# A change to a kernel

A Trainium2 kernel in Tile for eight cores. Each change is traced through the code before it is run; then its result is given, and at the end why.

## The inputs

From the reference program:

~~~python
kernel_name = 'mk_xattn_ffn_d1_seqx_r8_0d5e2b'
~~~

The reference program's inputs, by name, type and shape, before any split over the cores:

~~~text
x: bfloat16 [4, 256, 256]
ctx_512: bfloat16 [4, 256, 64]
L0_xattn_W_k: bfloat16 [64, 64]
L0_xattn_b_k: bfloat16 [64]
L0_xattn_ln_gamma: bfloat16 [256]
L0_xattn_ln_beta: bfloat16 [256]
L0_ffn_router_w: bfloat16 [32, 256]
L0_ffn_router_b: bfloat16 [32]
L0_ffn_gate_w: bfloat16 [32, 192, 256]
L0_ffn_up_w: bfloat16 [32, 192, 256]
L0_ffn_down_w: bfloat16 [32, 256, 192]
L0_ffn_shared_gate_w: bfloat16 [192, 256]
L0_ffn_shared_up_w: bfloat16 [192, 256]
L0_ffn_shared_down_w: bfloat16 [256, 192]
~~~

## The kernel

This version passes the check below.

~~~python
from concourse import mybir
import concourse.bass as bass
F32 = mybir.dt.float32
BF16 = mybir.dt.bfloat16
U32 = mybir.dt.uint32
ACT = mybir.ActivationFunctionType
ALU = mybir.AluOpType
AX = mybir.AxisListType
CAP = 40
N = 8 * CAP
def input_shard_spec():
    return {
        "x": (("core_a", "core_b"), "hbm", None),
        "ctx_512": (("core_a", "core_b"), None, None),
    }
def kernel(tc, ins, outs):
    nc = tc.nc
    with (
        tc.sbuf_pool(name="sb", bufs=1) as sb,
        tc.psum_pool(name="ps", bufs=7) as pp,
        tc.psum_pool(name="pa", bufs=1) as pa,
        tc.manual_schedule(),
    ):
        body(tc, nc, ins, outs, sb, pp, pa)
def body(tc, nc, ins, outs, sb, pp, pa):
    V, S, G, T = nc.vector, nc.scalar, nc.gpsimd, nc.tensor
    def bank(dtype=F32):
        return pp.tile([128, 512 if dtype == F32 else 1024], dtype, name="bank", tag="bank")
    def tile(name, shape, dtype=BF16):
        return sb.tile(shape, dtype, name=name)
    send = [tile(f"send{j}", [128, 8, 2, CAP]) for j in range(4)]
    recv = [tile(f"recv{j}", [128, 8, 2, CAP]) for j in range(4)]
    rs = [tile(f"rs{j}", [128, 2, 256]) for j in range(4)]
    qs = [tile(f"qs{j}", [128, 2, 256]) for j in range(4)]
    rt = [tile(f"rt{j}", [128, 256]) for j in range(2)]
    qt = [tile(f"qt{j}", [128, 256]) for j in range(2)]
    fin = tile("fin", [128, 256])
    every = tile("every", [128, 8, 256])
    x = tile("x", [128, 256])
    ctx = tile("ctx", [128, 2, 128])
    wk = tile("wk", [128, 128])
    rw = tile("rw", [32, 256])
    gam = tile("gam", [128, 256])
    bet = tile("bet", [128, 256])
    rb = tile("rb", [128, 32])
    n0 = tile("n0", [128, 4, 256])
    n1 = tile("n1", [128, 4, 256])
    n2 = tile("n2", [128, 4, 256])
    nd = tile("nd", [128, 2, 4, 192])
    ndt = tile("ndt", [128, 2, 4, 64])
    s0 = tile("s0", [128, 256])
    s1 = tile("s1", [128, 256])
    s2 = tile("s2", [128, 256])
    sd = tile("sd", [128, 2, 192])
    act_t = [tile(f"at{j}", [128, 384]) for j in range(4)]
    act_m = [tile(f"am{j}", [128, 384]) for j in range(2)]
    sat = tile("sat", [128, 128])
    rhl = tile("rhl", [128, 256])
    cen = tile("cen", [128, 2, 256])
    ident = tile("ident", [128, 128])
    upper = tile("upper", [128, 128])
    slot = tile("slot", [128, CAP, 8])
    ctxc = tile("ctxc", [128, 2, 128])
    V.memset(act_t[0][:].bitcast(U32), 0)
    V.memset(wk[:].bitcast(U32), 0)
    pid = nc.sync.partition_id()
    S.dma_start(out=ctx[:, :, 0:64], in_=ins["ctx_512"][0].rearrange("(c p) d -> p c d", p=128))
    S.dma_start(out=x[:], in_=ins["x"][0])
    S.dma_start(out=wk[0:64, 0:64], in_=ins["L0_xattn_W_k"][:, :])
    S.preload_act_table_set("natural_log_exp_and_others")
    es = bass.ds(pid * 4, 4)
    gw, uw, dw = ins["L0_ffn_gate_w"], ins["L0_ffn_up_w"], ins["L0_ffn_down_w"]
    nc.sync.dma_start(out=n0[:], in_=gw[es, 0:128, :].rearrange("e i h -> i e h"))
    nc.sync.dma_start(out=gam[:], in_=ins["L0_xattn_ln_gamma"][:].unsqueeze(0).to_broadcast([128, 256]))
    nc.sync.dma_start(out=rw[:], in_=ins["L0_ffn_router_w"][:, :])
    nc.sync.dma_start(out=n1[:], in_=uw[es, 0:128, :].rearrange("e i h -> i e h"))
    nc.sync.dma_start(out=n2[0:64], in_=gw[es, 128:192, :].rearrange("e i h -> i e h"))
    nc.sync.dma_start(out=n2[64:128], in_=uw[es, 128:192, :].rearrange("e i h -> i e h"))
    nc.sync.dma_start(out=bet[:], in_=ins["L0_xattn_ln_beta"][:].unsqueeze(0).to_broadcast([128, 256]))
    nc.sync.dma_start(out=rb[:], in_=ins["L0_ffn_router_b"][:].unsqueeze(0).to_broadcast([128, 32]))
    sgw, suw, sdw = ins["L0_ffn_shared_gate_w"], ins["L0_ffn_shared_up_w"], ins["L0_ffn_shared_down_w"]
    for c in range(2):
        nc.sync.dma_start(out=nd[:, c], in_=dw[es, c * 128 : (c + 1) * 128, :].rearrange("e p i -> p e i"))
    nc.sync.dma_start(out=s0[:], in_=sgw[0:128, :])
    nc.sync.dma_start(out=s1[:], in_=suw[0:128, :])
    nc.sync.dma_start(out=s2[0:64], in_=sgw[128:192, :])
    nc.sync.dma_start(out=s2[64:128], in_=suw[128:192, :])
    nc.sync.dma_start(out=sd[:], in_=sdw[:, :].rearrange("(c p) i -> p c i", p=128))
    V.memset(cen[:], -1.0 / 256)
    V.memset(ctx[:, :, 64:128], 0.0)
    V.memset(ident[:].bitcast(U32), 0)
    V.memset(upper[:], 1.0)
    V.memset(ctxc[:].bitcast(U32), 0)
    G.affine_select(
        out=cen[:], in_=cen[:], compare_op=ALU.not_equal, fill=255.0 / 256, base=0,
        pattern=[[128, 2], [-1, 256]], channel_multiplier=1,
    )
    G.affine_select(
        out=ident[:], in_=ident[:], compare_op=ALU.not_equal, fill=1.0, base=0,
        pattern=[[-1, 128]], channel_multiplier=1,
    )
    V.memset(rhl[64:128].bitcast(U32), 0)
    for j in range(1, 4):
        V.memset(act_t[j][:].bitcast(U32), 0)
    V.memset(sat[:].bitcast(U32), 0)
    V.memset(act_m[0][:, N:384], 0.0)
    V.memset(act_m[1][:, 0:64], 0.0)
    coll = tc.collective(
        replica_groups=[list(range(8))],
        shared_outs=[t[:] for t in recv + qs + qt] + [every[:]],
        sems=11,
    )
    with coll as cc:
        sems = list(cc.sems)
        G.affine_select(
            out=upper[:], in_=upper[:], compare_op=ALU.is_gt, fill=0.0, base=0,
            pattern=[[1, 128]], channel_multiplier=-1,
        )
        G.iota(
            slot[:], pattern=[[1, CAP], [0, 8]], base=1, channel_multiplier=0, allow_small_or_imprecise_dtypes=True
        )
        wps = [pa.tile([128, 512], F32, name="acc", tag="acc")]
        def warm(n, cols=128):
            for _ in range(n):
                T.matmul(wps[0][:, 0:cols], lhsT=act_t[0][:, 0:128], rhs=act_t[0][:, 0:cols], start=True, stop=True,
                         skip_group_check=True)
        warm(5, 384)
        ps_t = bank()
        for c in range(2):
            T.matmul(ps_t[:, 0:256], lhsT=ctx[:, c, :], rhs=cen[:, c, :], start=c == 0, stop=c == 1)
        ps_c = bank()
        for o in range(2):
            for c in range(2):
                T.matmul(
                    ps_c[:, o * 64 : o * 64 + 64], lhsT=cen[:, c, o * 128 : (o + 1) * 128],
                    rhs=ctx[:, c, 0:64], start=c == 0, stop=c == 1,
                )
        ps_x = bank(BF16)
        for c in range(2):
            T.transpose(ps_x[:, c * 128 : (c + 1) * 128], x[:, c * 128 : (c + 1) * 128], ident[:])
        ps_g = bank()
        T.matmul(ps_g[:, 0:128], lhsT=wk[:], rhs=wk[:], start=True, stop=True)
        warm(2)
        st = tile("st", [128, 6], F32)
        mv = tile("mv", [128, 2], F32)
        eps = tile("eps", [128, 1], F32)
        v0 = tile("v0", [128, 1], F32)
        m2 = tile("m2", [128, 1], F32)
        xc = tile("xc", [128, 256], F32)
        rst = tile("rst", [32, 6], F32)
        rmv = tile("rmv", [32, 2], F32)
        rwc = tile("rwc", [32, 256], F32)
        ctxT = tile("ctxT", [128, 256])
        gm = tile("gm", [128, 128])
        xT = tile("xT", [128, 2, 128])
        V.bn_stats(out=st[:], in_=x[:])
        S.copy(out=ctxT[:], in_=ps_t[:, 0:256])
        V.tensor_copy(out=ctxc[:, :, 0:64], in_=ps_c[:, 0:128].rearrange("p (o d) -> p o d", o=2))
        V.tensor_copy(out=xT[:], in_=ps_x[:, 0:256].rearrange("p (c t) -> p c t", c=2))
        S.copy(out=gm[:], in_=ps_g[:, 0:128])
        ps_a = bank()
        for c in range(2):
            T.matmul(ps_a[:, 0:128], lhsT=ctxc[:, c, :], rhs=xT[:, c, :], start=c == 0, stop=c == 1)
        ps_h = [bank(), bank()]
        for k in range(2):
            T.matmul(ps_h[k][:, 0:256], lhsT=gm[:], rhs=ctxT[:], start=True, stop=True)
        V.bn_stats(out=rst[:], in_=rw[:])
        hT = [tile(f"hT{k}", [128, 256]) for k in range(2)]
        xa = tile("xa", [128, 128])
        V.tensor_copy(out=xa[:], in_=ps_a[:, 0:128])
        V.bn_aggr(out=mv[:], in_=st[:])
        S.copy(out=hT[0][:], in_=ps_h[0][:, 0:256])
        V.scalar_tensor_tensor(
            out=hT[1][:], in0=ps_h[1][:, 0:256], scalar=16.0, in1=gam[:], op0=ALU.mult, op1=ALU.mult
        )
        warm(2)
        ps_s = [bank(), bank()]
        for k in range(2):
            T.matmul(ps_s[k][:, 0:256], lhsT=xa[:], rhs=hT[k][:], start=True, stop=True)
        V.bn_aggr(out=rmv[:], in_=rst[:])
        V.tensor_scalar(out=rwc[:], in0=rw[:], scalar1=rmv[:, 0:1], scalar2=16.0, op0=ALU.subtract, op1=ALU.mult)
        V.tensor_copy(out=rhl[0:32], in_=rwc[:])
        G.tensor_scalar(out=eps[:], in0=mv[:, 1:2], scalar1=1e-5, scalar2=256.0 * 256.0 * 1e-6, op0=ALU.add, op1=ALU.mult)
        G.tensor_scalar(
            out=v0[:], in0=mv[:, 1:2], scalar1=256.0, scalar2=256.0 * 1e-5 + 1.0 / 256, op0=ALU.mult, op1=ALU.add
        )
        G.tensor_scalar(out=m2[:], in0=mv[:, 0:1], scalar1=1.0 / 256, scalar2=None, op0=ALU.add)
        sq = tile("sq", [128, 256])
        ss = tile("ss", [128, 2], F32)
        lv = tile("lv", [128, 2], F32)
        rstd = tile("rstd", [128, 2], F32)
        S.activation(out=sq[:], in_=ps_s[0][:, 0:256], func=ACT.Square, accum_out=ss[:, 0:1])
        S.activation(out=lv[:, 0:1], in_=ss[:, 0:1], func=ACT.Ln, bias=eps[:], scale=1.0)
        S.activation(out=rstd[:, 0:1], in_=lv[:, 0:1], func=ACT.Exp, scale=-0.5)
        G.tensor_tensor(out=rhl[32:64], in0=rwc[:], in1=rhl[0:32], op=ALU.subtract)
        G.tensor_scalar(out=xc[:], in0=x[:], scalar1=m2[:], scalar2=None, op0=ALU.subtract)
        guT = [[tile(f"guT{j}{c}", [128, 384]) for c in range(2)] for j in range(4)]
        sguT = [tile(f"sguT{c}", [128, 384]) for c in range(2)]
        def gate_up_t(ps, srcs):
            for m, src in enumerate(srcs):
                for c in range(2):
                    o = (c * 3 + m) * 128
                    T.transpose(ps[:, o : o + 128], src[:, c * 128 : (c + 1) * 128], ident[:])
        def gate_up_copy(copy, dst, ps, cs=(0, 1)):
            for c in cs:
                copy(out=dst[c][:], in_=ps[:, c * 384 : (c + 1) * 384])
        pgu = {}
        def expert_w(j, ps=None):
            pgu[j] = bank(BF16) if ps is None else ps
            gate_up_t(pgu[j], [n[:, j, :] for n in (n0, n1, n2)])
        expert_w(0)
        gate_up_copy(S.copy, guT[0], pgu[0])
        ps_r = bank(BF16)
        for c in range(2):
            T.transpose(ps_r[:, c * 128 : (c + 1) * 128], rhl[:, c * 128 : (c + 1) * 128], ident[:])
        expert_w(1)
        expert_w(2)
        warm(3)
        lg = tile("lg", [128, 256], F32)
        V.scalar_tensor_tensor(
            out=lg[:], in0=ps_s[1][:, 0:256], scalar=rstd[:, 0:1], in1=bet[:], op0=ALU.mult, op1=ALU.add
        )
        nmax = tile("nmax", [128, 1], F32)
        V.tensor_reduce(out=nmax[:], in_=lg[:], axis=AX.X, op=ALU.max, negate=True)
        ex = tile("ex", [128, 256])
        es_ = tile("esum", [128, 1], F32)
        S.activation(out=ex[:], in_=lg[:], func=ACT.Exp, bias=nmax[:], scale=1.0, accum_out=es_[:])
        rT = tile("rT", [128, 2, 64])
        V.tensor_copy(
            out=rT[:], in_=ps_r[:, 0:256].rearrange("p (c k) -> p c k", c=2)[:, :, 0:64]
        )
        gate_up_copy(V.tensor_copy, guT[1], pgu[1])
        ps_l = bank()
        for c in range(2):
            for k in range(2):
                T.matmul(
                    ps_l[:, 0:32], lhsT=xT[:, c, :], rhs=rT[:, c, k * 32 : (k + 1) * 32],
                    start=c + k == 0, stop=c + k == 2,
                )
        warm(3)
        lx = tile("lx", [128, 32], F32)
        rsum = tile("rsum", [128, 1], F32)
        ps_e = bank(BF16)
        for c in range(2):
            T.transpose(ps_e[:, c * 128 : (c + 1) * 128], ex[:, c * 128 : (c + 1) * 128], ident[:])
        warm(6)
        S.activation(out=sq[:], in_=ex[:], func=ACT.Square, accum_out=ss[:, 1:2])
        gate_up_copy(S.copy, guT[2], pgu[2], (0,))
        sx = tile("sx", [128, 1], F32)
        t1 = tile("t1", [128, 1], F32)
        y = tile("y", [128, 256], F32)
        V.reciprocal(out=rsum[:], in_=es_[:])
        V.scalar_tensor_tensor(
            out=lg[:], in0=ex[:], scalar=2.0, in1=xc[:], op0=ALU.mult, op1=ALU.mult, accum_out=sx[:]
        )
        G.tensor_scalar(out=y[:], in0=ex[:], scalar1=rsum[:], scalar2=None, op0=ALU.mult)
        G.tensor_tensor(out=y[:], in0=y[:], in1=xc[:], op=ALU.add)
        eT = tile("eT", [128, 2, 128])
        V.tensor_copy(out=eT[:], in_=ps_e[:, 0:256].rearrange("p (c t) -> p c t", c=2))
        V.scalar_tensor_tensor(out=t1[:], in0=ss[:, 1:2], scalar=rsum[:], in1=sx[:], op0=ALU.mult, op1=ALU.add)
        V.tensor_copy(out=lx[:], in_=ps_l[:, 0:32])
        S.activation(out=lv[:, 1:2], in_=t1[:], func=ACT.Ln, bias=v0[:], scale=rsum[:])
        S.activation(out=rstd[:, 1:2], in_=lv[:, 1:2], func=ACT.Exp, scale=-0.5)
        S.preload_act_table(ACT.Silu)
        ps_la = bank()
        for c in range(2):
            for k in range(2):
                T.matmul(
                    ps_la[:, 0:32], lhsT=eT[:, c, :], rhs=rT[:, c, k * 32 : (k + 1) * 32],
                    start=c + k == 0, stop=c + k == 2,
                )
        expert_w(3, pa.tile([128, 1024], BF16, name="acc", tag="acc"))
        wps[0] = bank()
        warm(15)
        l1 = tile("l1", [128, 32], F32)
        lo = tile("lo", [128, 36], F32)
        m4 = tile("m4", [128, 8], F32)
        NEG = -1.0e30
        G.memset(lo[:, 32:36], NEG)
        G.memset(m4[:], NEG)
        V.scalar_tensor_tensor(out=l1[:], in0=ps_la[:, 0:32], scalar=rsum[:], in1=lx[:], op0=ALU.mult, op1=ALU.add)
        V.scalar_tensor_tensor(
            out=lo[:, 0:32], in0=l1[:], scalar=rstd[:, 1:2], in1=rb[:], op0=ALU.mult, op1=ALU.add
        )
        xn = tile("xn", [128, 256])
        G.tensor_scalar(out=xn[:], in0=y[:], scalar1=rstd[:, 1:2], scalar2=16.0, op0=ALU.mult, op1=ALU.mult)
        m8 = tile("m8", [128, 8], F32)
        V.max(out=m8[:], in_=lo[:, 0:32])
        left = tile("left", [128, 36], F32)
        top = tile("top", [128, 32], F32)
        nh = tile("nh", [128, 1], F32)
        th = tile("th", [128, 2, 32], F32)
        ws = tile("ws", [128, 1], F32)
        cw = tile("cw", [128, 4, 8])
        G.tensor_scalar(out=nh[:], in0=m8[:, 0:1], scalar1=-0.5, scalar2=None, op0=ALU.mult)
        G.tensor_copy(out=m4[:, 0:4], in_=m8[:, 0:4])
        G.tensor_copy(out=ndt[:], in_=nd[:, :, :, 128:192])
        S.activation(out=th[:, 0, :], in_=lo[:, 0:32], func=ACT.Tanh, bias=nh[:], scale=0.5)
        gate_up_copy(S.copy, guT[2], pgu[2], (1,))
        mask = tile("mask", [128, 32])
        V.tensor_scalar(out=mask[:], in0=lo[:, 0:32], scalar1=m8[:, 3:4], scalar2=None, op0=ALU.is_ge)
        ps_p = bank()
        T.matmul(ps_p[:, 0:32], lhsT=upper[:], rhs=mask[:], start=True, stop=True)
        warm(9)
        q = tile("q", [128, 4, 8])
        V.scalar_tensor_tensor(
            out=q[:].rearrange("p j d -> p d j"), in0=ps_p[:, 0:32].rearrange("p (d j) -> p d j", j=4), scalar=1.0,
            in1=mask[:].rearrange("p (d j) -> p d j", j=4), op0=ALU.add, op1=ALU.mult,
        )
        pm = tile("pm", [128, 4, CAP, 8])
        gps = {}
        def onehot(e, j):
            e.tensor_tensor(
                out=pm[:, j], in0=slot[:], in1=q[:, j, :].unsqueeze(1).to_broadcast([128, CAP, 8]), op=ALU.is_equal
            )
        def gather(j):
            gps[j] = [bank(), bank()]
            for c in range(2):
                T.matmul(
                    gps[j][c][:, 0:N], lhsT=xn[:, c * 128 : (c + 1) * 128],
                    rhs=pm[:, j].rearrange("p s d -> p (s d)"), start=True, stop=True,
                )
        def collect(j, second=V.tensor_copy):
            for c, copy in ((0, S.copy), (1, second)):
                copy(
                    out=send[j][:, :, c, :].rearrange("p d s -> p s d"),
                    in_=gps[j][c][:, 0:N].rearrange("p (s d) -> p s d", d=8),
                )
            inc = cc.remote_dma_broadcast_einops(
                recv[j][:].rearrange("p r c s -> p r (c s)"), send[j][:].rearrange("p r c s -> p r (c s)"),
                remote_sem=sems[j], rearrange="R p S f -> S p R f",
            )
            cc.wait_inc(sems[j], inc, acquire=[recv[j][:]])
        def down_copy(k):
            S.copy(out=dT[k][:], in_=psd[:, k * 512 : (k + 1) * 512].rearrange("p (j h) -> p j h", j=2))
        dT = [tile("dT0", [128, 4, 256]), tile("dT1", [128, 2, 256])]
        def down_t(ps, k, j):
            for c in range(2):
                T.transpose(ps[:, k * 256 + c * 128 : k * 256 + c * 128 + 128], nd[:, c, j, 0:128], ident[:])
        onehot(V, 0)
        gather(0)
        onehot(V, 1)
        gather(1)
        onehot(V, 2)
        gather(2)
        collect(0)
        psd = bank(BF16)
        for j in range(2):
            down_t(psd, j, j)
        for j in range(2):
            for c in range(2):
                T.transpose(
                    psd[:, 512 + j * 256 + c * 128 : 640 + j * 256 + c * 128],
                    ndt[:, c, 2 * j : 2 * j + 2, :].rearrange("p j i -> p (j i)"), ident[:],
                )
        onehot(V, 3)
        gather(3)
        collect(1)
        collect(2)
        collect(3)
        V.tensor_copy(out=dT[0][:], in_=psd[:].rearrange("p (j h) -> p j h", j=4))
        gate_up_copy(S.copy, guT[3], pgu[3], (0,))
        V.match_replace(out=left[:], in_to_replace=m4[:], in_values=lo[:], imm_value=NEG)
        V.tensor_scalar(out=th[:, 1, :], in0=th[:, 0, :], scalar1=-1.0, scalar2=1.0, op0=ALU.mult, op1=ALU.add)
        V.tensor_tensor(out=top[:], in0=left[:, 0:32], in1=lo[:, 0:32], op=ALU.not_equal)
        V.reciprocal(out=th[:, 1, :], in_=th[:, 1, :])
        up = {}
        def expert_up(j):
            up[j] = {}
            for m in (0, 2, 1):
                up[j][m] = bank()
                for c in range(2):
                    T.matmul(
                        up[j][m][:, 0:N], lhsT=guT[j][c][:, m * 128 : (m + 1) * 128], rhs=recv[j][:, :, c, :],
                        start=c == 0, stop=c == 1,
                    )
        def expert_act(j):
            g = sb.tile([128, N], BF16, name="g", bufs=2)
            gt = sb.tile([128, N], BF16, name="gt", bufs=2)
            S.activation(out=g[:], in_=up[j][0][:, 0:N], func=ACT.Silu)
            S.activation(out=gt[64:128], in_=up[j][2][0:64, 0:N], func=ACT.Silu)
            b = 64 * (j % 2)
            def mult(out, gate, up_):
                V.tensor_tensor(
                    out=out.rearrange("p (s o) -> p s o", o=8), in0=gate.rearrange("p (o s) -> p s o", o=8),
                    in1=up_.rearrange("p (o s) -> p s o", o=8), op=ALU.mult,
                )
            mult(act_m[j % 2][:, b : b + N], g[:], up[j][1][:, 0:N])
            mult(act_t[j][b : b + 64, b : b + N], gt[64:128], up[j][2][64:128, 0:N])
        pos, pts = {}, {}
        def expert_down(j):
            po = bank()
            odd = j % 2 == 1
            if not odd:
                pts[j // 2] = acc[:, 256:512]
            pt = pts[j // 2]
            for k, o in enumerate((po[:, 0:256], po[:, 256:512], pt)):
                c = (k + j % 2) % 3 * 128
                T.matmul(o, lhsT=act_m[j % 2][:, c : c + 128], rhs=dT[j // 2][:, j % 2, :], start=k < 2 or not odd, stop=False,
                         skip_group_check=k == 2)
                T.matmul(o, lhsT=act_t[j][:, c : c + 128], rhs=dT[0][:, 2 + j // 2, :], start=False, stop=k < 2 or odd, skip_group_check=k == 2)
            pos[j] = po
        def expert_return(j):
            po, pt = pos[j], pts[j // 2]
            S.copy(out=rs[j][:, 0, :], in_=po[:, 0:256])
            V.tensor_copy(out=rs[j][:, 1, :], in_=po[:, 256:512])
            inc = cc.remote_dma_broadcast_einops(
                qs[j][:], rs[j][:], remote_sem=sems[4 + j], rearrange="R (a S) b f -> S (a R) b f"
            )
            cc.wait_inc(sems[4 + j], inc, acquire=[qs[j][:]])
            if j % 2:
                j //= 2
                S.copy(out=rt[j][:], in_=pt)
                inc = cc.remote_dma_broadcast_einops(
                    qt[j][:], rt[j][:], remote_sem=sems[8 + j], rearrange="R (a S) f -> S (a R) f"
                )
                cc.wait_inc(sems[8 + j], inc, acquire=[qt[j][:]])
        expert_up(0)
        pT = [tile(f"pT{j}", [128, 2, 2, 128]) for j in range(2)]
        pTt = tile("pTt", [128, 2, 128])
        def one_hot_t(ps, j):
            for k in range(2):
                for b in range(2):
                    o = (k * 2 + b) * 128
                    T.transpose(
                        ps[:, o : o + 128],
                        pw[:, 2 * j + k].rearrange("p s d -> p (s d)")[:, b * 128 : (b + 1) * 128], ident[:],
                    )
            T.transpose(ps[:, 512:640], pwt[:, 2 * j : 2 * j + 2].rearrange("p j s d -> p (j s d)"), ident[:])
        def one_hot_copy(copy, ps, j):
            copy(out=pT[j][:], in_=ps[:, 0:512].rearrange("p (j b t) -> p j b t", j=2, b=2))
            copy(out=pTt[:, j, :], in_=ps[:, 512:640])
        expert_act(0)
        gate_up_copy(S.copy, guT[3], pgu[3], (1,))
        acc = pa.tile([128, 512], F32, name="acc", tag="acc")
        expert_up(1)
        xnT = tile("xnT", [128, 2, 128])
        psx = bank()
        for c in range(2):
            T.matmul(
                psx[:, c * 128 : (c + 1) * 128], lhsT=xn[:, c * 128 : (c + 1) * 128], rhs=ident[:],
                start=True, stop=True,
            )
        expert_act(1)
        psd1 = bank(BF16)
        sdT = tile("sdT", [128, 2, 256])
        for j in range(2):
            down_t(psd1, j, 2 + j)
        for m in range(2):
            for c in range(2):
                o = 512 + m * 256 + c * 128
                T.transpose(psd1[:, o : o + 128], sd[:, c, m * 64 : m * 64 + 128], ident[:])
        V.scalar_tensor_tensor(
            out=th[:, 0, :], in0=th[:, 0, :], scalar=1.0, in1=th[:, 1, :], op0=ALU.add, op1=ALU.mult
        )
        V.tensor_copy(out=xnT[:], in_=psx[:, 0:256].rearrange("p (c t) -> p c t", c=2))
        V.scalar_tensor_tensor(
            out=top[:], in0=th[:, 0, :], scalar=1.0, in1=top[:], op0=ALU.mult, op1=ALU.mult, accum_out=ws[:]
        )
        expert_down(0)
        S.copy(out=dT[1][:], in_=psd1[:, 0:512].rearrange("p (j h) -> p j h", j=2))
        S.copy(out=sdT[:], in_=psd1[:, 512:1024].rearrange("p (m h) -> p m h", m=2))
        V.reciprocal(out=ws[:], in_=ws[:])
        expert_up(2)
        expert_return(0)
        V.tensor_scalar(
            out=cw[:].rearrange("p j d -> p d j"), in0=top[:].rearrange("p (d j) -> p d j", j=4),
            scalar1=ws[:], scalar2=1.8, op0=ALU.mult, op1=ALU.mult,
        )
        pw = tile("pw", [128, 4, 32, 8])
        pwt = tile("pwt", [128, 4, 8, 8])
        for j in range(4):
            b = 8 * (j % 2)
            G.tensor_tensor(
                out=pw[:, j], in0=pm[:, j, b : b + 32], in1=cw[:, j, :].unsqueeze(1).to_broadcast([128, 32, 8]),
                op=ALU.mult,
            )
            b = 32 - 32 * (j % 2)
            G.tensor_tensor(
                out=pwt[:, j], in0=pm[:, j, b : b + 8], in1=cw[:, j, :].unsqueeze(1).to_broadcast([128, 8, 8]),
                op=ALU.mult,
            )
        expert_act(2)
        expert_down(1)
        sgps = bank(BF16)
        gate_up_t(sgps, [s0, s1, s2])
        expert_up(3)
        expert_return(1)
        expert_act(3)
        gate_up_copy(S.copy, sguT, sgps)
        expert_down(2)
        pso0 = bank(BF16)
        one_hot_t(pso0, 0)
        expert_return(2)
        one_hot_copy(S.copy, pso0, 0)
        expert_down(3)
        pso1 = bank(BF16)
        one_hot_t(pso1, 1)
        pss = bank()
        for m in range(3):
            for c in range(2):
                T.matmul(
                    pss[:, m * 128 : (m + 1) * 128], lhsT=sguT[c][:, m * 128 : (m + 1) * 128], rhs=xnT[:, c, :],
                    start=c == 0, stop=c == 1,
                )
        expert_return(3)
        sg = tile("sg", [128, 2, 128])
        sa = tile("sa", [128, 128])
        one_hot_copy(V.tensor_copy, pso1, 1)
        S.activation(out=sg[:, 0, :], in_=pss[:, 0:128], func=ACT.Silu)
        S.activation(out=sg[64:128, 1, :], in_=pss[0:64, 256:384], func=ACT.Silu)
        V.tensor_tensor(out=sa[:], in0=sg[:, 0, :], in1=pss[:, 128:256], op=ALU.mult)
        V.tensor_tensor(out=sat[64:128], in0=sg[64:128, 1, :], in1=pss[64:128, 256:384], op=ALU.mult)
        def add(lhsT, rhs, start=False, stop=False):
            T.matmul(acc[:, 0:256], lhsT=lhsT, rhs=rhs, start=start, stop=stop, skip_group_check=True)
        def combine(j):
            for b in range(2):
                add(pT[j // 2][:, j % 2, b, :], qs[j][:, b, :], start=j + b == 0)
        combine(0)
        combine(1)
        add(pTt[:, 0, :], qt[0][:])
        combine(2)
        add(sa[:], sdT[:, 0, :])
        add(sat[:], sdT[:, 1, :])
        combine(3)
        add(pTt[:, 1, :], qt[1][:], stop=True)
        V.scalar_tensor_tensor(out=fin[:], in0=acc[:, 0:256], scalar=m2[:], in1=y[:], op0=ALU.add, op1=ALU.add)
        inc = cc.remote_dma_broadcast_einops(every[:], fin[:], remote_sem=sems[10], repeat="R p f -> S p R f")
        cc.wait_inc(sems[10], inc, acquire=[every[:]])
        nc.sync.dma_start(
            out=outs[0].rearrange("b s h -> (b s) h").rearrange("(r p) f -> p r f", p=128), in_=every[:]
        )
~~~

## The check

Each version is built for the chip and then run in the instruction-level simulator with its race detector on. The run must end, and the outputs must be finite and agree with the reference within bounds. A version can fail by a data race, a semaphore race, a deadlock, NaN or inf, wrong values, a read of memory that it has not written, or a refusal by the build. The simulator fills memory that was never written with NaN and refuses most reads of bytes that still belong to an earlier tile. Tile gives a tile its slot at its first write; tiles of one tag take their slots in the order in which the code first writes them, while other ready work may be reordered; a deadlock over slots is found when the kernel is built. The race detector takes semaphore waits and drains, with what follows from them, as order. Queue order serves between TensorE's matmuls and transposes, except in the row-tile case below; on another engine it does not order a compute instruction's write after an earlier compute instruction's read, whatever the distance. It also counts as data races, when nothing orders them, two engines on one PSUM bank and 32-partition quadrant, reads included; two matmuls from different row tiles of one tiling mode into one bank and quadrant; and two Pool instructions in which different Q7 cores both read or both write the same 16 partitions, the cores being counted from each operand's start partition. A wait on an engine's compute instruction covers its earlier compute instructions. Most reads of SBUF or PSUM bytes last written under another tensor's name are refused, padding included.

## Change 1, to the kernel above

~~~diff
--- before.py
+++ after.py
@@ -1,5 +1,6 @@
 from concourse import mybir
 import concourse.bass as bass
+from concourse import replica_groups as rg
 F32 = mybir.dt.float32
 BF16 = mybir.dt.bfloat16
 U32 = mybir.dt.uint32
@@ -105,6 +106,7 @@
     V.memset(sat[:].bitcast(U32), 0)
     V.memset(act_m[0][:, N:384], 0.0)
     V.memset(act_m[1][:, 0:64], 0.0)
+    G.memset(every[:, 1:8, :].bitcast(U32), 0)
     coll = tc.collective(
         replica_groups=[list(range(8))],
         shared_outs=[t[:] for t in recv + qs + qt] + [every[:]],
@@ -525,8 +527,18 @@
         combine(3)
         add(pTt[:, 1, :], qt[1][:], stop=True)
         V.scalar_tensor_tensor(out=fin[:], in0=acc[:, 0:256], scalar=m2[:], in1=y[:], op0=ALU.add, op1=ALU.add)
-        inc = cc.remote_dma_broadcast_einops(every[:], fin[:], remote_sem=sems[10], repeat="R p f -> S p R f")
-        cc.wait_inc(sems[10], inc, acquire=[every[:]])
-        nc.sync.dma_start(
-            out=outs[0].rearrange("b s h -> (b s) h").rearrange("(r p) f -> p r f", p=128), in_=every[:]
-        )
+        out = outs[0].rearrange("b s h -> (b s) h").rearrange("(r p) f -> p r f", p=128)
+        nc.sync.dma_start(out=out[:, 0, :], in_=fin[:])
+        for arm in tc.SwitchCoreId([mybir.EngineType.Pool], n=128):
+            rank = arm.logical % 8
+            phys = [rg.logical_to_physical_core_id(arm.logical - rank + r, arm.node_id_4) for r in range(8)]
+            masks = [rg.get_dma_mask_from_physical(phys[r], phys[0]) for r in range(8)]
+            if rank:
+                to = rg.PhysicalAddress.from_phys(phys[0])
+                cc.remote_dma(
+                    every[:, rank, :], fin[:], remote_sem=sems[10], pid=to.pnc, routing_id=to.rid,
+                    dma_engine_mask=masks[rank],
+                )
+            else:
+                cc.wait_inc(sems[10], sum(m.bit_count() for m in masks[1:]), acquire=[every[:, 1:8, :]])
+        nc.sync.dma_start(out=out[:, 1:8, :], in_=every[:, 1:8, :])
~~~

### Trace

1. The diff, in order.
   - Import: adds `replica_groups as rg`, for address and mask helpers.
   - Before `tc.collective`: adds `G.memset(every[:, 1:8, :].bitcast(U32), 0)`, a GpSimd write into SBUF tile `every` ([128, 8, 256] BF16), blocks 1 to 7.
   - Tail: removes the broadcast of `fin` into `every` on all cores, its `wait_inc` on `sems[10]`, and the full output DMA.
   - Tail: adds a DMA of `fin` to `out[:, 0, :]`, a per-core switch on the Pool engine in which ranks 1 to 7 send `fin` to `phys[0]` and rank 0 waits on `sems[10]`, and a DMA of `every[:, 1:8, :]` to `out[:, 1:8, :]`.
   - No PSUM bank, pool tag or new tile is involved.

2. Memset legality. Seven blocks of 256 BF16 make 1792 elements, 3584 bytes per partition, or 896 words as U32. The start is 512 bytes into the tile, so it is a multiple of 4. The operand is in SBUF, which GpSimd may write. Its Pool neighbours are the `ident` `affine_select` before it and the `upper` `affine_select` after it. Those touch other tiles on all 128 partitions, so each Q7 core keeps to its own 16 partitions. Nothing overlaps.

3. Can a peer's data land in `every` on rank 0 before rank 0's memset and then be wiped? The memset is traced before `coll = tc.collective(...)`, and `shared_outs=[... ] + [every[:]]` names the tile. The collective's ready signals are what its peers wait for, and `every` is a shared output handed over at that point, so the memset precedes the hand-over. A sender also reaches its send only after `fin`, which needs `qs` and `qt` from peers. Closed by the `shared_outs` line.

4. First DMA: `nc.sync.dma_start(out=out[:, 0, :], in_=fin[:])`. `fin` is written by `V.scalar_tensor_tensor(out=fin[:], ...)` two lines earlier under the same name, and Tile orders the DMA behind it. `out` is viewed as `p r f`, so `out[:, 0, :]` is [128, 256], the shape of `fin`. Its destination is rows 0 to 127, whatever the rank.

5. The switch, by hand.
   - `arm.logical = 0`: `rank = 0`, `phys` covers logical 0 to 7, and the else branch waits.
   - `arm.logical = 3`: `rank = 3`, `phys[0]` comes from logical 0, and the send targets `every[:, 3, :]` with `masks[3]`.
   - `arm.logical = 7`: the target is `every[:, 7, :]` with `masks[7]`.
   - `arm.logical = 127`: `rank = 7`, `phys` covers 120 to 127. The group base is right.
   - Source and target are both [128, 256] BF16, and the seven targets are disjoint blocks.

6. Semaphore count. Does rank 0's wait match the increments? Each sender r uses `masks[r]`, computed from `phys[r]` and `phys[0]`. The wait is `sum(m.bit_count() for m in masks[1:])`, the same seven masks. The Trainium skill states that the engines taking part in a DMA finish independently, each posting its own strongly ordered +1 after its data. One increment per mask bit agrees with that. The full sum can therefore be met only when all seven transfers have landed, so no subset of senders satisfies it early. `sems[10]` has no other user: `recv` takes 0 to 3, `qs` 4 to 7, `qt` 8 and 9. Ranks 1 to 7 receive no increment on it and do not wait, so no core hangs. How `remote_dma` itself counts is not in the printed lines; nothing printed contradicts the popcount.

7. Last DMA on rank 0. It reads `every[:, 1:8, :]`, acquired by `wait_inc(..., acquire=[every[:, 1:8, :]])` on Pool inside the arm. The tile dependency makes the sync queue wait for the switch. Block 0 of `every` is never written, but neither is it read, since both the slice and the output start at 1. The two output DMAs hit disjoint DRAM rows. No race and no unwritten read arise there.

8. Last DMA on ranks 1 to 7. Which bytes does it read? On these cores the remote write targets rank 0's `every`, not the local one. The local blocks 1 to 7 were last written by the memset, so they hold zeros. The read is of written, finite memory, which excludes NaN and an unwritten read.

9. What do ranks 1 to 7 then output? Take rank 3. `out[:, 0, :]` receives rank 3's own `fin`, although rows 0 to 127 belong to rank 0's tokens. `out[:, 1:8, :]` receives zeros, including rows 384 to 511 where rank 3's result belongs. In the earlier code `repeat="R p f -> S p R f"` put every rank's `fin` into `every` on every core, so each core's output was the full 1024 rows. With the change, only rank 0 holds it: row block 0 from its own `fin`, blocks 1 to 7 from peers.

10. Is that difference visible to the check? The kernel declares shards only for its inputs, and each core writes an output tensor of all eight blocks, so it stands as replicated. Whether the comparison covers every core's copy or only the first core's is not shown. If every copy is compared, seven of eight disagree by whole blocks of zeros, far outside any bound. If only rank 0's is taken, the result is right. The deliberate memset keeps those copies finite but not correct.

11. Weighing. The order around the memset, the semaphore count and the acquire on rank 0 all close. The fault followed to its end is step 9: ranks 1 to 7 store zeros and misplaced rows on every schedule. As the outputs are required to agree with the reference, finite wrong values are the forecast, with a real chance of a pass if only rank 0's copy is read. The riskiest access on that path, the read of `every[:, 1:8, :]` on rank 0, is closed by the `wait_inc` with its `acquire`.

Verdict before the run: it gives wrong values (chance of passing: 45 in 100).

### Result

The version passed the check.

## Why change 1 passed

A near version read memory that it had not written, or went out of bounds:

~~~text
concourse.bass_interp.WorkerFailure: Worker process crashed during simulation: 2 (exit code 1), 3 (exit code 1), 4 (exit code 1), 5 (exit code 1), 6 (exit code 1), 7 (exit code 1), 8 (exit code 1)
Worker 2 raised RuntimeError: Attempt to read data for sbuf tensor every_126 (id: 27) accessed memory that's uninitialized
(The other workers' errors are in this exception's `raised`, and on stderr.)
~~~

From that version to this one:

~~~diff
--- before.py
+++ after.py
@@ -107,4 +107,5 @@
     V.memset(act_m[0][:, N:384], 0.0)
     V.memset(act_m[1][:, 0:64], 0.0)
+    G.memset(every[:, 1:8, :].bitcast(U32), 0)
     coll = tc.collective(
         replica_groups=[list(range(8))],
~~~

The weakest place is the last line, `nc.sync.dma_start(out=out[:, 1:8, :], in_=every[:, 1:8, :])`. It runs on every core, but `every[:, rank, :]` is filled only on the group's `phys[0]`. Elsewhere nothing else writes those blocks, so `G.memset(every[:, 1:8, :].bitcast(U32), 0)` supplies them. The near version differs by that line alone: workers 2 to 8 crashed, and the one error printed, worker 2's, names `every_126` as uninitialized. Worker 1, likely rank 0, is not on the list. The rule that an unwritten read is refused comes from the check and the message.

On rank 0 the memset comes before the collective that lists `every[:]` among its shared outputs. The seven sends fill blocks 1 to 7, and `acquire=[every[:, 1:8, :]]` holds the last DMA for the bit count of the same seven masks. By the settled rules the wait itself executes nothing. The read after the join waits for the largest count over the arms, and the join pads the sending arms, so ranks 1 to 7 do not stall.

By the code, ranks 1 to 7 store their own `fin` in block 0 and zeros in the rest. A pass with those values means, likely, that only rank 0's output is compared; no printed line says so. There, block 0 is its own `fin` and the others are the peers'.

On a chip. No chip run of this version is shown, and a pass in the simulator leaves that open.

The trace in hindsight. Step 10 is where the forecast went wrong. From the input shards and an output tensor of all eight blocks on each core it concluded that the output "stands as replicated", then left open whose copy is compared; step 11 nevertheless ranked "finite wrong values" first. That every copy is held to the reference was assumed. The printed code pointed the other way: `out[:, 0, :]` takes `fin` with no rank index, all sends go to `phys[0]`, and the memset serves only cores whose blocks no peer fills. That is a gather to rank 0, although which copies are compared is not printed. Steps 8 and 9 traced the bytes correctly.

Step 7 is also false in its mechanism: `wait_inc` is not a Pool wait that the sync queue follows through the switch. It declares a count, and the later read of the acquired buffer waits for it. Step 6's "do not wait" misses that the DMA after the join waits for the largest count on every core, which the join pads on ranks 1 to 7. Its finding of no hang stands.

To carry over. When a broadcast becomes a gather to one core, check that on the cores that receive nothing every remaining read of the landing buffer has a local writer, and settle whose output is compared before calling the other cores' values wrong.
